# Reordered per-slot schedules on the tensor, scalar, vector and gpsimd engines, with the vector engine's softmax-sum share moved to another head group

A Trainium2 kernel in raw Bass, reviewed for correctness before it was run.

## The reference

~~~python
import numpy as np
import jax
import jax.numpy as jnp
def _softmax(x, axis=-1):
    return jax.nn.softmax(x, axis=axis)
def _gelu(x):
    return jax.nn.gelu(x, approximate=True)
def _silu(x):
    return jax.nn.silu(x)
def _sigmoid(x):
    return jax.nn.sigmoid(x)
def _layernorm(x, axis=-1, eps=1e-05):
    m = jnp.mean(x, axis=axis, keepdims=True)
    v = jnp.var(x, axis=axis, keepdims=True)
    return (x - m) / jnp.sqrt(v + eps)
def _scatter_add(tgt, idx, src, axis=0):
    return tgt.at[idx].add(src)
def _segment_sum(src, seg, n):
    return jax.ops.segment_sum(src, seg, n)
kernel_name = 'mk_xattn_ffn_d1_seqx_r4_ac5f2b'
def setup_inputs(seed: int=0):
    np.random.seed(seed)
    _w = jnp.asarray
    def _rec_inputs():
        import jax
        import jax.numpy as jnp
        _rk = jax.random.key(seed)
        x = -0.0002928 + 1 * jax.random.normal(jax.random.fold_in(_rk, 1), (128, 128, 256), jnp.float32)
        _lenS = 128 - jax.random.randint(jax.random.fold_in(_rk, 7), (128,), 0, max(1, 128 // 4) + 1, jnp.int32)
        _lenS2 = 128 - jax.random.randint(jax.random.fold_in(_rk, 8), (128,), 0, max(1, 128 // 4) + 1, jnp.int32)
        _ctx_1024P = jax.random.normal(jax.random.fold_in(_rk, 11), (128, 16, 256), jnp.float32)
        _ctx_1024c = jax.random.dirichlet(jax.random.fold_in(_rk, 511), 0.3 * jnp.ones((16,), jnp.float32), (128, 128))
        _ctx_1024t = jnp.einsum('bsk,bkd->bsd', _ctx_1024c, _ctx_1024P)
        _ctx_1024t = _ctx_1024t * jax.lax.rsqrt(jnp.mean(jnp.square(_ctx_1024t)) + 1e-12) * 0.953939
        ctx_1024 = -1.39393e-06 + 0.999914 * (_ctx_1024t + 0.3 * jax.random.normal(jax.random.fold_in(_rk, 611), (128, 128, 256), jnp.float32))
        return (x, ctx_1024)
    x, ctx_1024 = _rec_inputs()
    def _L0_xattn_setup():
        import jax, jax.numpy as jnp
        import numpy as np
        import math
        B, T, E, H = (2, 512, 256, 16)
        D = E // H
        key = jax.random.key(seed)
        ks = jax.random.split(key, 8)
        s = 1.0 / math.sqrt(E)
        return {'input': jax.random.normal(ks[0], (B, T, E), jnp.float32), 'encoded_features': jax.random.normal(ks[1], (B, T, E), jnp.float32), 'Wq': jax.random.normal(ks[2], (E, E), jnp.float32) * s, 'bq': jnp.zeros((E,), jnp.float32), 'Wkv': jax.random.normal(ks[3], (E, 2 * E), jnp.float32) * s, 'bkv': jnp.zeros((2 * E,), jnp.float32), 'Wo': jax.random.normal(ks[4], (E, E), jnp.float32) * s, 'bo': jnp.zeros((E,), jnp.float32)}
    _L0_xattn_all = _L0_xattn_setup()
    _L0_xattn_in = {k: v for k, v in _L0_xattn_all.items() if k in ('Wq', 'bq', 'Wkv', 'bkv', 'Wo', 'bo')}
    del _L0_xattn_all
    def _L0_ffn_setup():
        import jax, jax.numpy as jnp
        import numpy as np
        CAPACITY_RATIO = 0.75
        key = jax.random.key(seed)
        k1, k2, k3 = jax.random.split(key, 3)
        B, L, D = (4, 2048, 256)
        x = jax.random.normal(k1, (B, L, D), dtype=jnp.float32)
        w_router = jax.random.normal(k2, (D,), dtype=jnp.float32) * 0.02
        w_block = jax.random.normal(k3, (D, D), dtype=jnp.float32) * 0.02
        return {'x': x, 'w_router': w_router, 'w_block': w_block}
    _L0_ffn_all = _L0_ffn_setup()
    _L0_ffn_in = {k: v for k, v in _L0_ffn_all.items() if k in ('w_router', 'w_block')}
    del _L0_ffn_all
    return {'x': x, 'ctx_1024': ctx_1024, 'L0_xattn_Wq': _L0_xattn_in['Wq'], 'L0_xattn_bq': _L0_xattn_in['bq'], 'L0_xattn_Wkv': _L0_xattn_in['Wkv'], 'L0_xattn_bkv': _L0_xattn_in['bkv'], 'L0_xattn_Wo': _L0_xattn_in['Wo'], 'L0_xattn_bo': _L0_xattn_in['bo'], 'L0_ffn_w_router': _L0_ffn_in['w_router'], 'L0_ffn_w_block': _L0_ffn_in['w_block']}
def reference(x, ctx_1024, L0_xattn_Wq, L0_xattn_bq, L0_xattn_Wkv, L0_xattn_bkv, L0_xattn_Wo, L0_xattn_bo, L0_ffn_w_router, L0_ffn_w_block):
    import jax
    import jax.numpy as jnp
    def _L0_xattn_ref(input, encoded_features, Wq, bq, Wkv, bkv, Wo, bo):
        import jax, jax.numpy as jnp
        import numpy as np
        import math
        B, T, E, H = (2, 512, 256, 16)
        D = E // H
        b, tq, _ = input.shape
        tk = encoded_features.shape[1]
        q = (input @ Wq + bq).reshape(b, tq, H, D).transpose(0, 2, 1, 3)
        kv = (encoded_features @ Wkv + bkv).reshape(b, tk, 2, H, D).transpose(2, 0, 3, 1, 4)
        k, v = (kv[0], kv[1])
        scores = jnp.einsum('bhqd,bhkd->bhqk', q, k) / math.sqrt(D)
        attn = jax.nn.softmax(scores, axis=2)
        out = jnp.einsum('bhqk,bhkd->bhqd', attn, v)
        out = out.transpose(0, 2, 1, 3).reshape(b, tq, H * D)
        return out @ Wo + bo
    def _L0_ffn_ref(x, w_router, w_block):
        import jax, jax.numpy as jnp
        import numpy as np
        CAPACITY_RATIO = 0.75
        B, L, D = x.shape
        k = max(1, int(L * CAPACITY_RATIO))
        scores = jnp.einsum('bld,d->bl', x, w_router)
        _, top_idx = jax.lax.top_k(scores, k)
        selected = jnp.take_along_axis(x, top_idx[:, :, None], axis=1)
        processed = jax.nn.gelu(jnp.einsum('bkd,de->bke', selected, w_block))
        batch_idx = jnp.arange(B)[:, None]
        out = x.at[batch_idx, top_idx].set(processed)
        return out
    x = x + _L0_xattn_ref(_layernorm(x, axis=-1), ctx_1024, L0_xattn_Wq, L0_xattn_bq, L0_xattn_Wkv, L0_xattn_bkv, L0_xattn_Wo, L0_xattn_bo)
    x = x + _L0_ffn_ref(_layernorm(x, axis=-1), L0_ffn_w_router, L0_ffn_w_block)
    return x
_drawn_inputs = setup_inputs
def setup_inputs(seed=0):
    import zlib
    import numpy as np
    out = dict(_drawn_inputs(seed))
    spreads = {'L0_xattn_bq': (0.0, 0.1), 'L0_xattn_bkv': (0.0, 0.1), 'L0_xattn_bo': (0.0, 0.1)}
    factors = {}
    for name, (base, spread) in spreads.items():
        noise = np.random.default_rng([zlib.crc32(name.encode()), seed]).standard_normal(out[name].shape)
        drawn = base * np.exp(spread * noise) if base else spread * noise
        out[name] = jnp.asarray(drawn.astype(out[name].dtype))
    for name, factor in factors.items():
        out[name] = (out[name] * factor).astype(out[name].dtype)
    return out
~~~

## The kernel before

This version passed the check below.

~~~python
from contextlib import ExitStack
import concourse.bass as bass
from concourse import mybir
def cross_attention_routed_ffn(
    nc: bass.Bass,
    x: bass.AP,
    ctx_in: bass.AP,
    w_q: bass.AP,
    b_q: bass.AP,
    w_kv: bass.AP,
    b_kv: bass.AP,
    w_o: bass.AP,
    b_o: bass.AP,
    w_router: bass.AP,
    w_block: bass.AP,
    out: bass.AP,
):
    f32 = mybir.dt.float32
    f32r = mybir.dt.float32r
    ALU = mybir.AluOpType
    ACT = mybir.ActivationFunctionType
    AX = mybir.AxisListType
    B, T, E = x.shape
    H = 16
    D = E // H
    P = 128
    C = E // P
    J = 4
    KEEP = int(T * 0.75)
    DROP = T - KEEP
    EPS = 1e-5
    LOWEST = -3.4028234663852886e38
    SCALE = 1.0 / D ** 0.5
    assert T == P and E == C * P and B % 16 == 0 and DROP % 8 == 0
    BODY = 16
    GROUP = 8
    DVE_SUMS = 1
    ZW = E + 2
    ctx = ExitStack()
    with ctx:
        def sb(name, shape, dt=f32):
            return ctx.enter_context(nc.sbuf_tensor(name, shape, dt))
        def sem(name):
            return ctx.enter_context(nc.semaphore(name))
        x_sb = sb("x_sb", [P, 8, E])
        c_sb = sb("c_sb", [P, 8, E])
        xb_sb = sb("xb_sb", [P, 8, E])
        xhat = sb("xhat", [P, 2, E])
        t_hi = sb("t_hi", [P, 4, 2, C, 2 * T], f32r)
        t_lo = sb("t_lo", [P, 4, 2, C, 2 * T], f32r)
        q_raw = sb("q_raw", [P, C, 2, T])
        q_eo = sb("q_eo", [P, 2, C, 2, 2, T])
        k_sb = sb("k_sb", [P, 2, C, 2 * T])
        v_sb = sb("v_sb", [P, 2, E])
        v_pad = sb("v_pad", [P, 2, H // 2, 2, 2 * D])
        e_sb = sb("e_sb", [P, 2, J, C, 2, T])
        o_hi = sb("o_hi", [P, 2, E], f32r)
        o_lo = sb("o_lo", [P, 2, E], f32r)
        x1_sb = sb("x1_sb", [P, 4, E])
        y_sb = sb("y_sb", [P, 16, E])
        y_hi = sb("y_hi", [P, 2, E], f32r)
        y_lo = sb("y_lo", [P, 2, E], f32r)
        z_sb = sb("z_sb", [P, 16, ZW])
        s_sb = sb("s_sb", [P, 16, E])
        w_hi = {n: sb(f"w_{n}_hi", [P, C, ZW if n == "z" else E], f32r) for n in "qkvoz"}
        w_lo = {n: sb(f"w_{n}_lo", [P, C, ZW if n == "z" else E], f32r) for n in "qkvoz"}
        bq_sb = sb("bq_sb", [P, C])
        bk_sb = sb("bk_sb", [P, C])
        bv_sb = sb("bv_sb", [P, E])
        bo_sb = sb("bo_sb", [P, E])
        ident = sb("ident", [P, P])
        head_mask = sb("head_mask", [P, 2])
        eps_sb = sb("eps_sb", [P, 1])
        minus_half = sb("minus_half", [P, 1])
        st1 = sb("st1", [P, 2, 6])
        mv1 = sb("mv1", [P, 4, 2])
        ve1 = sb("ve1", [P, 4])
        rstd1 = sb("rstd1", [P, 4])
        st2 = sb("st2", [P, 2, 6])
        mv2 = sb("mv2", [P, 4, 2])
        ve2 = sb("ve2", [P, 4])
        rstd2 = sb("rstd2", [P, 4])
        neg_max = sb("neg_max", [P, 2, H])
        sums = sb("sums", [P, 2, H])
        recip = sb("recip", [P, 2, H])
        fence_sb = sb("fence_sb", [1, 3])
        cand = sb("cand", [GROUP, T])
        top8 = sb("top8", [GROUP, 8])
        keep_row = sb("keep_row", [GROUP, T])
        keep_col = sb("keep_col", [P, 2, GROUP])
        raw = e_sb[:, :, :, :, :, :].rearrange("p a b c d e -> p (a b c d e)")
        raw_w, at = {}, 0
        for n in "qkvoz":
            width = ZW if n == "z" else E
            raw_w[n] = raw[:, at:at + C * width].rearrange("p (c e) -> p c e", c=C)
            at += C * width
        ps_s = ctx.enter_context(nc.psum_tensor("ps_s", [P, J, C, 2, T], f32))
        ps_a = ctx.enter_context(nc.psum_tensor("ps_a", [P, 512], f32))
        ps_y = ctx.enter_context(nc.psum_tensor("ps_y", [P, 512], f32))
        ps_attn, ps_proj = ps_a[:, 0:E], ps_a[:, E:2 * E]
        ps_vy = ps_y[:, 0:E]
        ps_cand, ps_keep = ps_y[0:GROUP, E:E + T], ps_y[:, E + T:E + T + GROUP]
        ps_t = ctx.enter_context(nc.psum_tensor("ps_t", [P, 512], f32))
        ps_q = ctx.enter_context(nc.psum_tensor("ps_q", [P, 512], f32))
        x_in = [sem(f"x_in{i}") for i in range(8)]
        c_in = [sem(f"c_in{i}") for i in range(8)]
        stored = [sem(f"stored{i}") for i in range(4)]
        w_in = sem("w_in")
        const_ready = sem("const_ready")
        mask_step = sem("mask_step")
        v_pad_zero = sem("v_pad_zero")
        parity_ready = sem("parity_ready")
        head_mask_ready = sem("head_mask_ready")
        w_hi_ready = sem("w_hi_ready")
        w_lo_ready = sem("w_lo_ready")
        st1_ready, mv1_ready, ve1_ready, rstd1_ready = sem("st1_r"), sem("mv1_r"), sem("ve1_r"), sem("rstd1_r")
        st2_ready, mv2_ready, ve2_ready, rstd2_ready = sem("st2_r"), sem("mv2_r"), sem("ve2_r"), sem("rstd2_r")
        xhat_ready = sem("xhat_ready")
        xb_ready = sem("xb_ready")
        t_mm = sem("t_mm")
        t_hi_ready = sem("t_hi_ready")
        t_lo_ready = sem("t_lo_ready")
        q_mm = sem("q_mm")
        q_raw_ready = sem("q_raw_ready")
        q_eo_ready = sem("q_eo_ready")
        k_mm = sem("k_mm")
        k_ready = sem("k_ready")
        s_mm = [sem(f"s_mm{j}") for j in range(J)]
        max_ready = [sem(f"max_ready{j}") for j in range(J)]
        exp_ready = [sem(f"exp_ready{j}") for j in range(J)]
        sum_ready = sem("sum_ready")
        recip_ready = sem("recip_ready")
        v_mm = sem("v_mm")
        v_ready = sem("v_ready")
        v_pad_ready = sem("v_pad_ready")
        a_mm = sem("a_mm")
        o_hi_ready = sem("o_hi_ready")
        o_lo_ready = sem("o_lo_ready")
        o_mm = sem("o_mm")
        x1_ready = sem("x1_ready")
        y_ready = sem("y_ready")
        y_mm = sem("y_mm")
        y_hi_ready = sem("y_hi_ready")
        y_lo_ready = sem("y_lo_ready")
        z_mm = sem("z_mm")
        z_ready = sem("z_ready")
        s_ready = sem("s_ready")
        gelu_ready = sem("gelu_ready")
        d_ready = sem("d_ready")
        score_mm = sem("score_mm")
        cand_ready = sem("cand_ready")
        top_found = sem("top_found")
        top_dropped = sem("top_dropped")
        keep_row_ready = sem("keep_row_ready")
        keep_mm = sem("keep_mm")
        keep_col_ready = sem("keep_col_ready")
        final_ready = sem("final_ready")
        block = ctx.enter_context(nc.Block())
        class Slot:
            def __init__(self, eng, i, u, values):
                self.eng, self.i, self.u, self.values = eng, i, u, values
            def has(self, lag, count=1):
                if not isinstance(self.i, int):
                    return True
                b = BODY * self.i + self.u + lag
                return 0 <= b and b + count <= B
            def rows(self, dram, lag, count):
                b = self.u + lag
                view = dram.rearrange("(n b) t e -> n t b e", b=BODY)
                return view[self.i + b // BODY, :, b % BODY:b % BODY + count, :]
            def value(self, k):
                if isinstance(self.i, int):
                    assert BODY * self.i + k > 0
                    return min(BODY * self.i + k, B)
                assert BODY + k > 0
                if k not in self.values:
                    self.values[k] = self.eng.snap(self.i * BODY + k)
                return self.values[k]
            def upto(self, lag):
                return self.value(self.u + lag + 1)
            def dma(self, lag, per):
                return (self.u + lag) % 16 // per
            def landed(self, lag):
                return self.value((self.u + lag) // 16 * 16 + 16)
        def run(eng, slot, first, last):
            n = B // BODY
            for u in range(first, BODY):
                slot(Slot(eng, 0, u, {}))
            with eng.Fori(1, n - 1) as i:
                values = {}
                for u in range(BODY):
                    slot(Slot(eng, i, u, values))
            for u in range(last - (n - 1) * BODY):
                slot(Slot(eng, n - 1, u, {}))
        def group_at(s, phase, lag):
            return s.u % GROUP == phase and s.has(-lag, GROUP)
        FIRST, LAST = -6, B + 10
        @block.sync
        def _(sp):
            for n, src in (("q", w_q), ("k", w_kv[:, 0:E]), ("v", w_kv[:, E:2 * E]), ("o", w_o)):
                sp.dma_start(raw_w[n], src.rearrange("(c p) e -> p c e", p=P)).then_inc(w_in, 16)
            sp.dma_start(raw_w["z"][:, :, 0:E], w_block.rearrange("(c p) e -> p c e", p=P)).then_inc(w_in, 16)
            with nc.allow_non_contiguous_dma(reason="vectors of 256 elements, once"):
                sp.dma_start(raw_w["z"][:, :, E:E + 1], w_router.rearrange("(c p a) -> p c a", p=P, a=1)).then_inc(w_in, 16)
                sp.dma_start(bq_sb[:, :], b_q.rearrange("(c p) -> p c", p=P)).then_inc(w_in, 16)
                sp.dma_start(bk_sb[:, :], b_kv[0:E].rearrange("(c p) -> p c", p=P)).then_inc(w_in, 16)
            sp.dma_start(bv_sb[:, :], b_kv[E:2 * E].rearrange("(a e) -> a e", a=1).to_broadcast([P, E])).then_inc(w_in, 16)
            sp.dma_start(bo_sb[:, :], b_o.rearrange("(a e) -> a e", a=1).to_broadcast([P, E])).then_inc(w_in, 16)
            def slot(s):
                if s.u % 2 == 0 and s.has(10):
                    if s.has(3):
                        sp.wait_ge(xhat_ready, s.upto(3))
                    if s.has(3):
                        sp.wait_ge(xb_ready, s.upto(3))
                    if s.has(3):
                        sp.wait_ge(t_mm, s.upto(3))
                    r = (s.u + 10) % 8
                    n = ((s.u + 10) // 2) % 8
                    sp.dma_start(x_sb[:, r:r + 2, :], s.rows(x, 10, 2)).then_inc(x_in[n], 16)
                    sp.dma_start(c_sb[:, r:r + 2, :], s.rows(ctx_in, 10, 2)).then_inc(c_in[n], 16)
                for phase, lag in ((0, 16), (2, 14)):
                    if s.u % GROUP == phase and s.has(-lag, 4):
                        sp.wait_ge(final_ready, s.upto(3 - lag))
                        r = (s.u - lag) % 16
                        sp.dma_start(s.rows(out, -lag, 4),
                                     s_sb[:, r:r + 4, :]).then_inc(stored[(r // 4) % 4], 16)
            run(sp, slot, -10, LAST + 3)
            for n in range(4):
                sp.wait_ge(stored[n], B)
        @block.tensor
        def _(pe):
            pe.wait_ge(const_ready, 1)
            pe.wait_ge(w_hi_ready, 1)
            pe.wait_ge(w_lo_ready, 1)
            def three_terms(dst, lhs, rhs):
                terms = [(a, b) for a, b in ((0, 0), (1, 0), (0, 1))]
                for c in range(C):
                    for n, (a, b) in enumerate(terms):
                        last = nc.tensor.matmul(dst, lhs(a, c), rhs(b, c), start=(c == 0 and n == 0),
                                                stop=(c == C - 1 and n == len(terms) - 1))
                return last
            def scores(s, j):
                if not s.has(0):
                    return
                r2, h = (s.u // 2) % 2, s.u % 2
                if j == 0 and h == 0:
                    pe.wait_ge(q_eo_ready, s.upto(1))
                    pe.wait_ge(k_ready, s.upto(1))
                if s.has(-1):
                    pe.wait_ge(exp_ready[j], s.upto(-1))
                rows = slice(32 * j, 32 * j + 32)
                for c in range(C):
                    mm = nc.tensor.matmul(ps_s[:, j, c, :, :], k_sb[rows, r2, c, h * T:(h + 1) * T],
                                          q_eo[rows, r2, c, h, :, :], start=True, stop=True)
                mm.then_inc(s_mm[j], 1)
            def transpose_inputs(s):
                if not s.has(4):
                    return
                pe.wait_ge(xhat_ready, s.upto(4))
                if s.u % 2 == 0:
                    pe.wait_ge(c_in[s.dma(4, 2)], s.landed(4))
                if s.has(3):
                    pe.wait_ge(t_lo_ready, s.upto(3))
                if s.has(-4):
                    pe.wait_ge(z_ready, s.upto(-4))
                for kind in range(2):
                    for c in range(C):
                        src = (xhat[:, s.u % 2, c * P:(c + 1) * P] if kind == 0
                               else c_sb[:, (s.u + 4) % 8, c * P:(c + 1) * P])
                        n = kind * C + c
                        mm = nc.tensor.transpose(ps_t[:, n * T:(n + 1) * T], src, ident[:, :])
                mm.then_inc(t_mm, 1)
            def values(s):
                if not s.has(0):
                    return
                if s.has(-3):
                    pe.wait_ge(y_lo_ready, s.upto(-3))
                if group_at(s, 3, 11):
                    pe.wait_ge(cand_ready, s.upto(-4))
                if group_at(s, 6, 14):
                    pe.wait_ge(keep_col_ready, s.upto(-7))
                pair, h = (s.u // 2) % 4, s.u % 2
                three_terms(ps_vy,
                            lambda a, c: (t_hi, t_lo)[a][:, pair, 1, c, h * T:(h + 1) * T],
                            lambda a, c: (w_hi, w_lo)[a]["v"][:, c, :]).then_inc(v_mm, 1)
            def block_product(s):
                if not s.has(-3):
                    return
                pe.wait_ge(y_lo_ready, s.upto(-3))
                pe.wait_ge(t_lo_ready, s.upto(4))
                three_terms(ps_t[:, 0:ZW],
                            lambda a, c: (y_hi, y_lo)[a][:, (s.u - 3) % 2, c * T:(c + 1) * T],
                            lambda a, c: (w_hi, w_lo)[a]["z"][:, c, :]).then_inc(z_mm, 1)
            def attention(s):
                if not s.has(-1):
                    return
                r = (s.u - 1) % 2
                pe.wait_ge(v_pad_ready, s.upto(-1))
                if s.has(-2):
                    pe.wait_ge(x1_ready, s.upto(-2))
                for c in range(C):
                    for par in range(2):
                        for j in range(J):
                            mm = nc.tensor.matmul(ps_attn[32 * j:32 * j + 32, c * T:(c + 1) * T],
                                                  v_pad[:, r, c * J + j, par, :], e_sb[:, r, j, c, par, :],
                                                  start=(par == 0), stop=(par == 1))
                mm.then_inc(a_mm, 1)
            def queries_or_keys(s):
                kind, lag = (0, 3) if s.u % 2 == 1 else (1, 2)
                if not s.has(lag):
                    return
                pair = ((s.u + lag) // 2) % 4
                if kind == 0:
                    pe.wait_ge(t_lo_ready, s.upto(4))
                    if s.has(2):
                        pe.wait_ge(k_ready, s.upto(2))
                else:
                    pe.wait_ge(q_raw_ready, s.upto(3))
                w = "qk"[kind]
                for m in range(C):
                    mm = three_terms(ps_q[:, m * 2 * T:(m + 1) * 2 * T],
                                     lambda a, c: (w_hi, w_lo)[a][w][:, c, m * P:(m + 1) * P],
                                     lambda a, c: (t_hi, t_lo)[a][:, pair, kind, c, :])
                mm.then_inc((q_mm, k_mm)[kind], 2)
            def projection(s):
                if not s.has(-1):
                    return
                pe.wait_ge(o_lo_ready, s.upto(-1))
                three_terms(ps_proj,
                            lambda a, c: (o_hi, o_lo)[a][:, (s.u - 1) % 2, c * T:(c + 1) * T],
                            lambda a, c: (w_hi, w_lo)[a]["o"][:, c, :]).then_inc(o_mm, 1)
            def transpose_y(s):
                if not s.has(-2):
                    return
                pe.wait_ge(y_ready, s.upto(-2))
                pe.wait_ge(v_ready, s.upto(0))
                for c in range(C):
                    mm = nc.tensor.transpose(ps_vy[:, c * T:(c + 1) * T], y_sb[:, (s.u - 2) % 16, c * P:(c + 1) * P], ident[:, :])
                mm.then_inc(y_mm, 1)
            def router(s):
                if group_at(s, 2, 10):
                    pe.wait_ge(z_ready, s.upto(-3))
                    pe.wait_ge(v_ready, s.upto(0))
                    r = (s.u - 10) % 16
                    nc.tensor.transpose(ps_cand, z_sb[:, r:r + GROUP, E], ident[:, :]).then_inc(score_mm, 8)
                if group_at(s, 5, 13):
                    pe.wait_ge(keep_row_ready, s.upto(-6))
                    pe.wait_ge(v_ready, s.upto(0))
                    nc.tensor.transpose(ps_keep, keep_row[:, :], ident[0:GROUP, 0:GROUP]).then_inc(keep_mm, 8)
            def slot(s):
                scores(s, 0)
                transpose_inputs(s)
                scores(s, 1)
                values(s)
                scores(s, 2)
                block_product(s)
                attention(s)
                scores(s, 3)
                queries_or_keys(s)
                router(s)
                transpose_y(s)
                projection(s)
            run(pe, slot, FIRST, LAST)
        @block.scalar
        def _(act):
            act.wait_ge(w_in, 160)
            act.wait_ge(const_ready, 1)
            for n in "qkvoz":
                last = nc.scalar.copy(w_hi[n][:, :, :], raw_w[n])
            last.then_inc(w_hi_ready, 1)
            act.wait_ge(w_lo_ready, 1)
            def exps(s, j):
                if not s.has(0):
                    return
                r = s.u % 2
                act.wait_ge(max_ready[j], s.upto(0))
                if j == 0:
                    if s.has(-2):
                        act.wait_ge(a_mm, s.upto(-2))
                    if s.has(-2):
                        act.wait_ge(recip_ready, s.upto(-2))
                for c in range(C):
                    for par in range(2):
                        h = c * 2 * J + 2 * j + par
                        extra = {} if j < DVE_SUMS else {"accum_out": sums[:, r, h:h + 1]}
                        last = nc.scalar.activation(e_sb[:, r, j, c, par, :], ps_s[:, j, c, par, :], ACT.Exp,
                                                    bias=neg_max[:, r, h:h + 1], **extra)
                last.then_inc(exp_ready[j], 1)
            def y_high(s):
                if s.has(-3):
                    act.wait_ge(y_mm, s.upto(-3))
                    if s.has(-5):
                        act.wait_ge(z_mm, s.upto(-5))
                    nc.scalar.copy(y_hi[:, (s.u - 3) % 2, :], ps_vy).then_inc(y_hi_ready, 1)
            def inputs_high(s):
                if s.has(4):
                    act.wait_ge(t_mm, s.upto(4))
                    if s.has(-4):
                        act.wait_ge(v_mm, s.upto(-4))
                    pair, h = ((s.u + 4) // 2) % 4, s.u % 2
                    nc.scalar.copy(t_hi[:, pair, :, :, h * T:(h + 1) * T].rearrange("p k c t -> p (k c) t"),
                                   ps_t[:, :].rearrange("p (n t) -> p n t", t=T)).then_inc(t_hi_ready, 1)
            def keys(s):
                if s.u % 2 == 1 and s.has(1):
                    act.wait_ge(k_mm, s.upto(2))
                    if s.has(-2):
                        act.wait_ge(s_mm[J - 1], s.upto(-2))
                    for c in range(C):
                        last = nc.scalar.activation(k_sb[:, ((s.u + 1) // 2) % 2, c, :], ps_q[:, c * 2 * T:(c + 1) * 2 * T],
                                                    ACT.Identity, bias=bk_sb[:, c:c + 1])
                    last.then_inc(k_ready, 2)
            def attention_high(s):
                if s.has(-1):
                    act.wait_ge(a_mm, s.upto(-1))
                    if s.has(-3):
                        act.wait_ge(o_mm, s.upto(-3))
                    nc.scalar.copy(o_hi[:, (s.u - 1) % 2, :], ps_attn).then_inc(o_hi_ready, 1)
            def product_copy(s):
                if s.has(-3):
                    act.wait_ge(z_mm, s.upto(-3))
                    if s.has(-16):
                        act.wait_ge(final_ready, s.upto(-16))
                    nc.scalar.copy(z_sb[:, (s.u - 3) % 16, :], ps_t[:, 0:ZW]).then_inc(z_ready, 1)
            def gelu(s):
                if group_at(s, 3, 11):
                    act.wait_ge(z_ready, s.upto(-4))
                    r = (s.u - 11) % 16
                    z = z_sb[:, r:r + GROUP, 0:E]
                    nc.scalar.activation(z, z, ACT.Gelu_apprx_tanh).then_inc(gelu_ready, 8)
            def slot(s):
                y_high(s)
                keys(s)
                inputs_high(s)
                if group_at(s, 3, 11):
                    gelu(s)
                    attention_high(s)
                    exps(s, 0)
                    exps(s, 1)
                    exps(s, 2)
                    product_copy(s)
                    exps(s, 3)
                else:
                    exps(s, 0)
                    exps(s, 1)
                    exps(s, 2)
                    attention_high(s)
                    product_copy(s)
                    exps(s, 3)
            run(act, slot, FIRST, LAST)
        @block.vector
        def _(dve):
            nc.vector.memset(v_pad[:, :, :, :, :], 0.0).then_inc(v_pad_zero, 1)
            dve.wait_ge(const_ready, 1)
            nc.vector.tensor_reduce(head_mask[:, :], ident[:, :].rearrange("p (g q d) -> p q g d", q=2, d=D), AX.XY,
                                    ALU.add).then_inc(parity_ready, 1)
            dve.wait_ge(parity_ready, 1)
            nc.vector.tensor_scalar(head_mask[:, :], head_mask[:, :], SCALE, None, ALU.mult).then_inc(head_mask_ready, 1)
            dve.wait_ge(w_hi_ready, 1)
            for n in "qkvoz":
                last = nc.vector.tensor_tensor(w_lo[n][:, :, :], raw_w[n], w_hi[n][:, :, :].bitcast(f32), ALU.subtract)
            last.then_inc(w_lo_ready, 1)
            def maxima(s, j):
                if not s.has(0):
                    return
                dve.wait_ge(s_mm[j], s.upto(0))
                nc.vector.tensor_reduce(neg_max[:, s.u % 2, :].rearrange("p (c j q) -> p j c q", c=C, j=J)[:, j, :, :],
                                        ps_s[:, j, :, :, :], AX.X, ALU.max, negate=True).then_inc(max_ready[j], 1)
            def residual(s):
                if s.has(-2):
                    dve.wait_ge(o_mm, s.upto(-2))
                    dve.wait_ge(xb_ready, s.upto(-2))
                    if s.has(-6):
                        dve.wait_ge(s_ready, s.upto(-6))
                    nc.vector.tensor_tensor(x1_sb[:, (s.u - 2) % 4, :], ps_proj, xb_sb[:, (s.u - 2) % 8, :],
                                            ALU.add).then_inc(x1_ready, 1)
            def stats2(s):
                if s.has(-2):
                    dve.wait_ge(x1_ready, s.upto(-2))
                    nc.vector.bn_stats(st2[:, (s.u - 2) % 2, :], x1_sb[:, (s.u - 2) % 4, :]).then_inc(st2_ready, 1)
            def aggregate2(s):
                if s.has(-2):
                    dve.wait_ge(st2_ready, s.upto(-2))
                    fence(1)
                    nc.vector.bn_aggr(mv2[:, (s.u - 2) % 4, :], st2[:, (s.u - 2) % 2, :]).then_inc(mv2_ready, 1)
            def norm2(s):
                if s.has(-2):
                    r = (s.u - 2) % 4
                    dve.wait_ge(rstd2_ready, s.upto(-2))
                    if s.has(-16):
                        dve.wait_ge(d_ready, s.upto(-16))
                    if s.has(-16):
                        dve.wait_ge(s_ready, s.upto(-16))
                    nc.vector.tensor_scalar(y_sb[:, (s.u - 2) % 16, :], x1_sb[:, r, :], mv2[:, r, 0:1], rstd2[:, r:r + 1],
                                            ALU.subtract, ALU.mult).then_inc(y_ready, 1)
            def stats1(s):
                if s.has(6):
                    if s.u % 2 == 0:
                        dve.wait_ge(x_in[s.dma(6, 2)], s.landed(6))
                    nc.vector.bn_stats(st1[:, s.u % 2, :], x_sb[:, (s.u + 6) % 8, :]).then_inc(st1_ready, 1)
            def aggregate1(s):
                if s.has(6):
                    dve.wait_ge(st1_ready, s.upto(6))
                    fence(0)
                    nc.vector.bn_aggr(mv1[:, (s.u + 6) % 4, :], st1[:, s.u % 2, :]).then_inc(mv1_ready, 1)
            def norm1(s):
                if s.has(5):
                    r = (s.u + 5) % 4
                    dve.wait_ge(rstd1_ready, s.upto(5))
                    if s.has(3):
                        dve.wait_ge(t_mm, s.upto(3))
                    nc.vector.tensor_scalar(xhat[:, (s.u + 5) % 2, :], x_sb[:, (s.u + 5) % 8, :], mv1[:, r, 0:1],
                                            rstd1[:, r:r + 1], ALU.subtract, ALU.mult).then_inc(xhat_ready, 1)
            def inverse_sums(s):
                if s.has(-1):
                    dve.wait_ge(exp_ready[J - 1], s.upto(-1))
                    dve.wait_ge(sum_ready, s.upto(-1))
                    if s.has(-3):
                        dve.wait_ge(v_pad_ready, s.upto(-3))
                    nc.vector.reciprocal(recip[:, (s.u - 1) % 2, :], sums[:, (s.u - 1) % 2, :]).then_inc(recip_ready, 1)
            def dve_sums(s):
                if s.has(0):
                    dve.wait_ge(exp_ready[DVE_SUMS - 1], s.upto(0))
                    nc.vector.tensor_reduce(
                        sums[:, s.u % 2, :].rearrange("p (c j q) -> p j c q", c=C, j=J)[:, 0:DVE_SUMS, :, :],
                        e_sb[:, s.u % 2, 0:DVE_SUMS, :, :, :], AX.X, ALU.add).then_inc(sum_ready, 1)
            def inputs_low(s):
                if s.has(4):
                    pair, h = ((s.u + 4) // 2) % 4, s.u % 2
                    dve.wait_ge(t_hi_ready, s.upto(4))
                    part = (slice(None), pair, slice(None), slice(None), slice(h * T, (h + 1) * T))
                    nc.vector.tensor_tensor(t_lo[part].rearrange("p k c t -> p (k c) t"),
                                            ps_t[:, :].rearrange("p (n t) -> p n t", t=T),
                                            t_hi[part].rearrange("p k c t -> p (k c) t").bitcast(f32),
                                            ALU.subtract).then_inc(t_lo_ready, 1)
            def y_low(s):
                if s.has(-3):
                    dve.wait_ge(y_hi_ready, s.upto(-3))
                    nc.vector.tensor_tensor(y_lo[:, (s.u - 3) % 2, :], ps_vy, y_hi[:, (s.u - 3) % 2, :].bitcast(f32),
                                            ALU.subtract).then_inc(y_lo_ready, 1)
            def attention_low(s):
                if s.has(-1):
                    dve.wait_ge(o_hi_ready, s.upto(-1))
                    nc.vector.tensor_tensor(o_lo[:, (s.u - 1) % 2, :], ps_attn, o_hi[:, (s.u - 1) % 2, :].bitcast(f32),
                                            ALU.subtract).then_inc(o_lo_ready, 1)
            def queries(s):
                if s.u % 2 == 0 and s.has(2):
                    dve.wait_ge(q_mm, s.upto(3))
                    if s.has(1):
                        dve.wait_ge(q_eo_ready, s.upto(1))
                    nc.vector.tensor_tensor(q_raw[:, :, :, :].rearrange("p c b t -> p c (b t)"),
                                            ps_q[:, :].rearrange("p (c t) -> p c t", c=C),
                                            bq_sb[:, :].rearrange("p (c a) -> p c a", a=1).to_broadcast([P, C, 2 * T]),
                                            ALU.add).then_inc(q_raw_ready, 2)
            def values(s):
                if s.has(0):
                    dve.wait_ge(v_mm, s.upto(0))
                    if s.has(-2):
                        dve.wait_ge(v_pad_ready, s.upto(-2))
                    nc.vector.tensor_tensor(v_sb[:, s.u % 2, :], ps_vy, bv_sb[:, :], ALU.add).then_inc(v_ready, 1)
            def fence(n):
                nc.vector.memset(fence_sb[:, n:n + 1], 0.0)
            def router(s, part):
                phase, lag = s.u % GROUP, s.u % GROUP + GROUP
                if phase not in (3, 4, 5, 6) or not s.has(-lag, GROUP):
                    return
                step = 4 * (phase - 3) + part
                if step == 0:
                    dve.wait_ge(score_mm, s.upto(7 - lag))
                    nc.vector.tensor_scalar(cand[:, :], ps_cand[:, ::-1], -1.0, None, ALU.mult).then_inc(cand_ready, 8)
                elif step <= 8:
                    rnd, replace = divmod(step - 1, 2)
                    if replace:
                        dve.wait_ge(top_found, s.upto(2 * rnd + 1 - lag))
                        fence(2)
                        nc.vector.match_replace(cand[:, :], top8[:, :], cand[:, :], LOWEST).then_inc(top_dropped, 2)
                    else:
                        if rnd == 0:
                            dve.wait_ge(cand_ready, s.upto(7 - lag))
                        else:
                            dve.wait_ge(top_dropped, s.upto(2 * rnd - 1 - lag))
                        fence(2)
                        nc.vector.max(top8[:, :], cand[:, :]).then_inc(top_found, 2)
                elif step == 9:
                    dve.wait_ge(top_dropped, s.upto(7 - lag))
                    if s.has(-1 - lag):
                        dve.wait_ge(keep_mm, s.upto(-1 - lag))
                    nc.vector.tensor_scalar(keep_row[:, ::-1], cand[:, :], LOWEST, None, ALU.is_gt).then_inc(keep_row_ready, 8)
                elif step == 12:
                    dve.wait_ge(keep_mm, s.upto(7 - lag))
                    nc.vector.tensor_copy(keep_col[:, ((s.u - lag) // 8) % 2, :], ps_keep).then_inc(keep_col_ready, 8)
            def final(s):
                for phase, lag in ((6, 14), (7, 13), (0, 12), (1, 11)):
                    if s.u % GROUP == phase and s.has(-lag, 2):
                        dve.wait_ge(d_ready, s.upto(1 - lag))
                        if phase == 6:
                            dve.wait_ge(keep_col_ready, s.upto(7 - lag))
                        for b in range(2):
                            k = s.u - lag + b
                            nc.vector.scalar_tensor_tensor(s_sb[:, k % 16, :], z_sb[:, k % 16, 0:E],
                                                           keep_col[:, (k // 8) % 2, k % 8:k % 8 + 1], s_sb[:, k % 16, :],
                                                           ALU.mult, ALU.add).then_inc(final_ready, 1)
            def slot(s):
                residual(s)
                inverse_sums(s)
                y_low(s)
                router(s, 0)
                stats2(s)
                maxima(s, 0)
                aggregate2(s)
                inputs_low(s)
                maxima(s, 1)
                router(s, 1)
                values(s)
                norm1(s)
                maxima(s, 2)
                norm2(s)
                router(s, 2)
                stats1(s)
                queries(s)
                aggregate1(s)
                router(s, 3)
                attention_low(s)
                maxima(s, 3)
                dve_sums(s)
                final(s)
            run(dve, slot, FIRST, LAST)
        @block.gpsimd
        def _(pool):
            nc.gpsimd.memset(ident[:, :], 0.0).then_inc(mask_step, 1)
            nc.gpsimd.memset(eps_sb[:, :], EPS).then_inc(mask_step, 1)
            nc.gpsimd.memset(minus_half[:, :], -0.5).then_inc(mask_step, 1)
            nc.gpsimd.memset(raw_w["z"][:, :, E + 1:E + 2], 0.0).then_inc(mask_step, 1)
            pool.wait_ge(mask_step, 4)
            nc.gpsimd.affine_select(out=ident[:, :], in_=ident[:, :], compare_op=ALU.not_equal, fill=1.0, base=0,
                                    pattern=[[-1, P]], channel_multiplier=1).then_inc(const_ready, 1)
            pool.wait_ge(w_in, 160)
            pool.wait_ge(head_mask_ready, 1)
            pool.wait_ge(v_pad_zero, 1)
            def rstd(s, lag, mv, ve, dst, mv_ready, ve_ready, ready):
                r = (s.u + lag) % 4
                pool.wait_ge(mv_ready, s.upto(lag))
                nc.gpsimd.tensor_tensor(ve[:, r:r + 1], mv[:, r, 1:2], eps_sb[:, :], ALU.add).then_inc(ve_ready, 1)
                pool.wait_ge(ve_ready, s.upto(lag))
                nc.gpsimd.tensor_tensor(dst[:, r:r + 1], ve[:, r:r + 1], minus_half[:, :], ALU.pow).then_inc(ready, 1)
            def values_over_sums(s):
                if s.has(-1):
                    r = (s.u - 1) % 2
                    pool.wait_ge(recip_ready, s.upto(-1))
                    pool.wait_ge(v_ready, s.upto(-1))
                    if s.has(-3):
                        pool.wait_ge(a_mm, s.upto(-3))
                    for par in range(2):
                        src = v_sb[:, r, :].rearrange("p (g q d) -> p g q d", q=2, d=D)[:, :, par, :]
                        rec = recip[:, r, :].rearrange("p (g q a) -> p g q a", q=2, a=1)[:, :, par, :]
                        last = nc.gpsimd.tensor_tensor(v_pad[:, r, :, par, par * D:(par + 1) * D], src,
                                                       rec.to_broadcast([P, H // 2, D]), ALU.mult)
                    last.then_inc(v_pad_ready, 1)
            def residual_sum(s):
                if s.has(-3):
                    pool.wait_ge(y_ready, s.upto(-3))
                    if (s.u - 3) % 4 == 0 and s.has(-19):
                        pool.wait_ge(stored[s.dma(-19, 4)], s.landed(-19))
                    nc.gpsimd.tensor_tensor(s_sb[:, (s.u - 3) % 16, :], x1_sb[:, (s.u - 3) % 4, :], y_sb[:, (s.u - 3) % 16, :],
                                            ALU.add).then_inc(s_ready, 1)
            def queries_even_odd(s):
                if s.u % 2 == 0 and s.has(2):
                    pool.wait_ge(q_raw_ready, s.upto(3))
                    if s.has(-1):
                        pool.wait_ge(s_mm[J - 1], s.upto(-1))
                    for par in range(2):
                        last = nc.gpsimd.tensor_tensor(q_eo[:, ((s.u + 2) // 2) % 2, :, :, par, :], q_raw[:, :, :, :],
                                                       head_mask[:, par:par + 1].rearrange("p (a b c) -> p a b c", a=1, b=1).to_broadcast([P, C, 2, T]),
                                                       ALU.mult)
                    last.then_inc(q_eo_ready, 2)
            def input_and_bias(s):
                if s.has(3):
                    if s.u % 2 == 1:
                        pool.wait_ge(x_in[s.dma(3, 2)], s.landed(3))
                    if s.has(-5):
                        pool.wait_ge(x1_ready, s.upto(-5))
                    nc.gpsimd.tensor_tensor(xb_sb[:, (s.u + 3) % 8, :], x_sb[:, (s.u + 3) % 8, :], bo_sb[:, :],
                                            ALU.add).then_inc(xb_ready, 1)
            def gelu_minus_y(s):
                for phase, lag in ((4, 12), (5, 11), (6, 10), (7, 9)):
                    if s.u % GROUP == phase and s.has(-lag, 2):
                        pool.wait_ge(gelu_ready, s.upto(-phase - 1))
                        for b in range(2):
                            k = (s.u - lag + b) % 16
                            nc.gpsimd.tensor_tensor(z_sb[:, k, 0:E], z_sb[:, k, 0:E], y_sb[:, k, :], ALU.subtract).then_inc(d_ready, 1)
            def slot(s):
                values_over_sums(s)
                residual_sum(s)
                if s.has(-2):
                    rstd(s, -2, mv2, ve2, rstd2, mv2_ready, ve2_ready, rstd2_ready)
                gelu_minus_y(s)
                input_and_bias(s)
                if s.has(6):
                    rstd(s, 6, mv1, ve1, rstd1, mv1_ready, ve1_ready, rstd1_ready)
                queries_even_odd(s)
            run(pool, slot, FIRST, LAST)
_INS = ["x", "ctx_1024", "L0_xattn_Wq", "L0_xattn_bq", "L0_xattn_Wkv", "L0_xattn_bkv", "L0_xattn_Wo", "L0_xattn_bo",
        "L0_ffn_w_router", "L0_ffn_w_block"]
def kernel(**inputs):
    import numpy as _np
    import concourse.bacc as _bacc
    from concourse import mybir as _mybir
    from concourse.bass_utils import run_bass_kernel_spmd as _run
    nc = _bacc.Bacc("TRN2", target_bir_lowering=False, num_devices=1)
    arrays, args = {}, []
    for name in _INS:
        a = _np.ascontiguousarray(inputs[name])
        arrays[f"in_{name}"] = a
        args.append(nc.dram_tensor(f"in_{name}", a.shape, _mybir.dt.from_np(a.dtype), kind="ExternalInput").ap())
    shape = inputs["x"].shape
    args.append(nc.dram_tensor("out", shape, _mybir.dt.float32, kind="ExternalOutput").ap())
    cross_attention_routed_ffn(nc, *args)
    r = _run(nc, [arrays], core_ids=[0])
    return r.results[0]["out"]
~~~

## The change

The change retunes the software pipeline of the cross-attention and routed-FFN kernel. Each engine's work within a slot is put in a new order so that waits fall later and engines idle less. The eleven router steps get explicit positions among the vector engine's other work. The vector engine now sums the exponentials of head group 1 instead of group 0, and the scalar engine accumulates the other three.

~~~diff
--- before.py
+++ after.py
@@ -350,17 +350,17 @@
             def slot(s):
                 scores(s, 0)
                 transpose_inputs(s)
                 scores(s, 1)
-                values(s)
                 scores(s, 2)
-                block_product(s)
                 attention(s)
                 scores(s, 3)
+                values(s)
+                block_product(s)
                 queries_or_keys(s)
+                projection(s)
                 router(s)
                 transpose_y(s)
-                projection(s)
             run(pe, slot, FIRST, LAST)
         @block.scalar
         def _(act):
             act.wait_ge(w_in, 160)
@@ -373,17 +373,15 @@
                 if not s.has(0):
                     return
                 r = s.u % 2
                 act.wait_ge(max_ready[j], s.upto(0))
-                if j == 0:
-                    if s.has(-2):
-                        act.wait_ge(a_mm, s.upto(-2))
-                    if s.has(-2):
-                        act.wait_ge(recip_ready, s.upto(-2))
+                if j == 0 and s.has(-2):
+                    act.wait_ge(a_mm, s.upto(-2))
+                    act.wait_ge(recip_ready, s.upto(-2))
                 for c in range(C):
                     for par in range(2):
                         h = c * 2 * J + 2 * j + par
-                        extra = {} if j < DVE_SUMS else {"accum_out": sums[:, r, h:h + 1]}
+                        extra = {} if j == DVE_SUMS else {"accum_out": sums[:, r, h:h + 1]}
                         last = nc.scalar.activation(e_sb[:, r, j, c, par, :], ps_s[:, j, c, par, :], ACT.Exp,
                                                     bias=neg_max[:, r, h:h + 1], **extra)
                 last.then_inc(exp_ready[j], 1)
             def y_high(s):
@@ -427,26 +425,25 @@
                     r = (s.u - 11) % 16
                     z = z_sb[:, r:r + GROUP, 0:E]
                     nc.scalar.activation(z, z, ACT.Gelu_apprx_tanh).then_inc(gelu_ready, 8)
             def slot(s):
+                keys(s)
                 y_high(s)
-                keys(s)
                 inputs_high(s)
-                if group_at(s, 3, 11):
-                    gelu(s)
+                exps(s, 0)
+                if s.u % GROUP != 3:
                     attention_high(s)
-                    exps(s, 0)
                     exps(s, 1)
                     exps(s, 2)
                     product_copy(s)
                     exps(s, 3)
                 else:
-                    exps(s, 0)
                     exps(s, 1)
+                    attention_high(s)
                     exps(s, 2)
-                    attention_high(s)
+                    exps(s, 3)
                     product_copy(s)
-                    exps(s, 3)
+                    gelu(s)
             run(act, slot, FIRST, LAST)
         @block.vector
         def _(dve):
             nc.vector.memset(v_pad[:, :, :, :, :], 0.0).then_inc(v_pad_zero, 1)
@@ -518,12 +515,12 @@
                         dve.wait_ge(v_pad_ready, s.upto(-3))
                     nc.vector.reciprocal(recip[:, (s.u - 1) % 2, :], sums[:, (s.u - 1) % 2, :]).then_inc(recip_ready, 1)
             def dve_sums(s):
                 if s.has(0):
-                    dve.wait_ge(exp_ready[DVE_SUMS - 1], s.upto(0))
+                    dve.wait_ge(exp_ready[DVE_SUMS], s.upto(0))
                     nc.vector.tensor_reduce(
-                        sums[:, s.u % 2, :].rearrange("p (c j q) -> p j c q", c=C, j=J)[:, 0:DVE_SUMS, :, :],
-                        e_sb[:, s.u % 2, 0:DVE_SUMS, :, :, :], AX.X, ALU.add).then_inc(sum_ready, 1)
+                        sums[:, s.u % 2, :].rearrange("p (c j q) -> p j c q", c=C, j=J)[:, DVE_SUMS, :, :],
+                        e_sb[:, s.u % 2, DVE_SUMS, :, :, :], AX.X, ALU.add).then_inc(sum_ready, 1)
             def inputs_low(s):
                 if s.has(4):
                     pair, h = ((s.u + 4) // 2) % 4, s.u % 2
                     dve.wait_ge(t_hi_ready, s.upto(4))
@@ -558,13 +555,13 @@
                         dve.wait_ge(v_pad_ready, s.upto(-2))
                     nc.vector.tensor_tensor(v_sb[:, s.u % 2, :], ps_vy, bv_sb[:, :], ALU.add).then_inc(v_ready, 1)
             def fence(n):
                 nc.vector.memset(fence_sb[:, n:n + 1], 0.0)
-            def router(s, part):
-                phase, lag = s.u % GROUP, s.u % GROUP + GROUP
-                if phase not in (3, 4, 5, 6) or not s.has(-lag, GROUP):
-                    return
-                step = 4 * (phase - 3) + part
+            def router(s, step):
+                phase = (3, 3, 3, 3, 4, 4, 4, 4, 5, 5, 6)[step]
+                lag = phase + GROUP
+                if not group_at(s, phase, lag):
+                    return
                 if step == 0:
                     dve.wait_ge(score_mm, s.upto(7 - lag))
                     nc.vector.tensor_scalar(cand[:, :], ps_cand[:, ::-1], -1.0, None, ALU.mult).then_inc(cand_ready, 8)
                 elif step <= 8:
@@ -584,9 +581,9 @@
                     dve.wait_ge(top_dropped, s.upto(7 - lag))
                     if s.has(-1 - lag):
                         dve.wait_ge(keep_mm, s.upto(-1 - lag))
                     nc.vector.tensor_scalar(keep_row[:, ::-1], cand[:, :], LOWEST, None, ALU.is_gt).then_inc(keep_row_ready, 8)
-                elif step == 12:
+                elif step == 10:
                     dve.wait_ge(keep_mm, s.upto(7 - lag))
                     nc.vector.tensor_copy(keep_col[:, ((s.u - lag) // 8) % 2, :], ps_keep).then_inc(keep_col_ready, 8)
             def final(s):
                 for phase, lag in ((6, 14), (7, 13), (0, 12), (1, 11)):
@@ -599,31 +596,38 @@
                             nc.vector.scalar_tensor_tensor(s_sb[:, k % 16, :], z_sb[:, k % 16, 0:E],
                                                            keep_col[:, (k // 8) % 2, k % 8:k % 8 + 1], s_sb[:, k % 16, :],
                                                            ALU.mult, ALU.add).then_inc(final_ready, 1)
             def slot(s):
+                router(s, 10)
+                stats1(s)
+                router(s, 0)
+                queries(s)
+                router(s, 4)
+                router(s, 1)
+                inverse_sums(s)
+                maxima(s, 0)
                 residual(s)
-                inverse_sums(s)
+                norm1(s)
+                router(s, 2)
+                maxima(s, 1)
+                aggregate1(s)
+                router(s, 5)
+                router(s, 3)
+                stats2(s)
+                maxima(s, 2)
+                router(s, 6)
+                router(s, 8)
                 y_low(s)
-                router(s, 0)
-                stats2(s)
-                maxima(s, 0)
                 aggregate2(s)
                 inputs_low(s)
-                maxima(s, 1)
-                router(s, 1)
+                maxima(s, 3)
                 values(s)
-                norm1(s)
-                maxima(s, 2)
+                router(s, 9)
                 norm2(s)
-                router(s, 2)
-                stats1(s)
-                queries(s)
-                aggregate1(s)
-                router(s, 3)
                 attention_low(s)
-                maxima(s, 3)
+                final(s)
                 dve_sums(s)
-                final(s)
+                router(s, 7)
             run(dve, slot, FIRST, LAST)
         @block.gpsimd
         def _(pool):
             nc.gpsimd.memset(ident[:, :], 0.0).then_inc(mask_step, 1)
@@ -687,17 +691,17 @@
                         for b in range(2):
                             k = (s.u - lag + b) % 16
                             nc.gpsimd.tensor_tensor(z_sb[:, k, 0:E], z_sb[:, k, 0:E], y_sb[:, k, :], ALU.subtract).then_inc(d_ready, 1)
             def slot(s):
+                residual_sum(s)
                 values_over_sums(s)
-                residual_sum(s)
+                input_and_bias(s)
+                queries_even_odd(s)
                 if s.has(-2):
                     rstd(s, -2, mv2, ve2, rstd2, mv2_ready, ve2_ready, rstd2_ready)
                 gelu_minus_y(s)
-                input_and_bias(s)
                 if s.has(6):
                     rstd(s, 6, mv1, ve1, rstd1, mv1_ready, ve1_ready, rstd1_ready)
-                queries_even_odd(s)
             run(pool, slot, FIRST, LAST)
 _INS = ["x", "ctx_1024", "L0_xattn_Wq", "L0_xattn_bq", "L0_xattn_Wkv", "L0_xattn_bkv", "L0_xattn_Wo", "L0_xattn_bo",
         "L0_ffn_w_router", "L0_ffn_w_block"]
 def kernel(**inputs):
~~~

## The check

The check is the build for the chip, then a run in the instruction-level simulator with its race detector on. The run must end, and the outputs must be finite and agree with the reference within bounds. The ways it can end:

A. it passes
B. a data race: two accesses to the same memory (SBUF, PSUM or DRAM) that nothing orders, a PSUM bank conflict among them
C. a semaphore race: a wait that different increments can meet, or an increment or clear that is not ordered with a wait and can change what the wait sees
D. deadlock or hang: instructions wait on each other for ever, whether the build finds the cycle, the simulator stops, or the run times out
E. NaN or inf turns up in an output or on the way
F. wrong values: finite, but they differ from the reference by more than the check allows
G. a read of memory that was never written or still holds another tile's data, or an access out of bounds
H. the build refuses the kernel: no space, an operand or instruction that the hardware rules do not allow, or a check of the builder such as low-precision accumulation
I. the chip stops the program with an error

## The review, before the run

Write t for a slot. Every wait still carries its old lag. The question is which orderings came only from program order within an engine and are now gone.

**Deadlock.** Traced for slot t:
- PE `attention` needs `v_pad_ready` (pool t, after DVE `inverse_sums` t) and `x1_ready` (DVE `residual` t). Of this slot's maxima, at most `maxima(s, 0)` comes before either, and PE has already fed it.
- PE `values` needs `y_low` t, which sits behind `maxima` 0 to 2 only. `maxima(s, 3)` needs `scores(s, 3)`, which precedes `values`.
- `projection` needs `attention_low`. That sits behind DVE `values` and `norm2`, and pool's `rstd2` runs after `aggregate2`.
- Router steps 0 and 10 need PE slot t-1 only.

No cycle found.

**Router counts.** Phase 3 runs steps 0,1,2,3, phase 4 runs 4,5,6,7, phase 5 runs 8,9 and phase 6 runs 10. Each is in ascending order within the new slot. `top_found` and `top_dropped` still rise by 2 four times per group, and the waits equal base + 2(rnd+1) and base + 2·rnd. Safe.

**Sums.** Columns h = 8c + 2j + par with j = 1 are written by DVE and the rest by `accum_out`. The reduction has shapes [P,C,2,T] to [P,C,2]. `exp_ready[1]` guards the read and `sum_ready` guards `inverse_sums`. Reuse is held by `recip_ready` at lag -2. Safe.

**SBUF rings.**
- `xhat` is held by `t_mm`, and `x1_sb` by `s_ready` at lag -6.
- `q_eo` and `k_sb` are held by `s_mm[3]`, and `v_pad` by `a_mm` at lag -3.
- `z_sb` is held by `final_ready`, and `gelu` still waits for `z_ready`.
- `st1` and `mv1` reuse is ordered through `rstd1_ready`.

All safe.

**PSUM banks.**
- `ps_s` has one bank per j, serialised PE, DVE, ACT, PE.
- `ps_t` and `ps_q` remain serial.
- In `ps_a`, `attention` waits for `x1_ready` and `projection` for `o_lo_ready`, so it remains serial.

**The `ps_y` bank deserves the least trust.** `ps_vy` (columns 0–255), `ps_cand` (partitions 0–7, columns 256–383) and `ps_keep` (128 partitions, 8 columns) share one 2 KiB bank. The Trainium skill, "PSUM — Partial Sum Buffer", says two engines in the same bank and quadrant at once collide, even at disjoint columns and even read against read.

Previously DVE ran `y_low(s)` and then `router(s, 0)`, which held both step 0 and the `keep_col` step. `y_low` waits for `y_hi_ready`, which needs `y_mm`. Hence both bank reads came after PE `transpose_y` of slot t-1 and after ACT `y_high` of slot t. PE `values` then waited for `cand_ready` or `keep_col_ready`, so the bank had one user at a time.

Now `router(s, 10)` opens the slot, `router(s, 0)` is third, and `y_low` comes much later. At phase 6:
- Step 10 waits only for `keep_mm`, attached to PE's `ps_keep` transpose in slot t-1.
- The very next PE instructions are `transpose_y`, two transposes into `ps_vy`. Their waits, `y_ready` and `v_ready` of slot t-1, are normally met already.
- DVE `tensor_copy(keep_col..., ps_keep)` therefore reads the bank with no order against those writes, in all four quadrants.
- ACT `y_high` waits for `y_mm` and `z_mm`, never for `keep_col_ready`, so its read of `ps_vy` is unordered with the copy too.

Phase 3 repeats this: step 0 waits for `score_mm`, which PE posts just before `transpose_y`, and reads `ps_cand` in quadrant 0. Between DVE `norm2` of t-1 and these reads, no wait depends on `y_mm`: `attention_low`, `final`, `dve_sums` and `stats1` wait on other things.

The overlap is likely in time as well. DVE wakes on `keep_mm` exactly when PE starts the two transposes. The bytes are disjoint, so values would come out right if bank sharing were ignored. That is the main way this could still pass.

Chances: A 0.15, B 0.76, C 0.01, D 0.03, E 0.01, F 0.01, G 0.01, H 0.01, I 0.01.

Forecast: B.

## The result

The version failed with a data race.

~~~text
PsumBankConflict: PSUM bank conflict (core 0): DVE READ(ps_y) and the earlier PE WRITE(ps_y) both use PSUM bank 5, partitions 0-31, and nothing orders them: the earlier instruction is PE instruction #669 and engine DVE is only synchronized with PE instructions through #667. Two engines may not access one 2048-byte PSUM bank within the same 32-partition quadrant at the same time, reads included and whether or not their bytes overlap (here partitions 0-127 on PE and 0-7 on DVE): the bank is one single-ported RAM per partition and the hardware does not arbitrate. On trn2 the NEFF runs to completion and NRT reports TRAINIUM_NC_ERROR_TYPE_PSUM_COLLISION (NRT_EXEC_COMPLETED_WITH_ERR, code 1004), a colliding read can return corrupted data and a colliding Activation or DVE write is mostly dropped; measured for every pairing of a PE write, an Activation read or write and a DVE read or write in one block, clean across quadrants and across banks. Order the two with a semaphore wait, or put them on different banks. (neuron-cc's scheduler fences such pairs, in a pass concourse does not run; Tile serializes the accesses to each PSUM bank.)
Prior Instruction I-1145 :  PE Matmult out=[dt.float32@ps_y_set+128:[[512, 128], [1, 128]]] in=[dt.float32@ident_set:[[128, 128], [1, 128]], dt.float32@y_sb_set+2176:[[4096, 128], [1, 128]]] start_tensor_calc=True stop_tensor_calc=True is_transpose=True tile_size=(128, 128) tile_position=(0, 0)  update:S[y_mm]++1
Current Instruction I-6413 : DVE TensorScalarPtr out=[dt.float32@cand_set:[[128, 8], [1, 128]]] in=[dt.float32@ps_y_set+383:[[512, 8], [-1, 128]], -1] op0=AluOpType.mult reverse0=False op1=AluOpType.bypass reverse1=False apply_transpose=False is_tensor_scalar_addr=False is_scalar_tensor_tensor=False is_tensor_tensor_scan=False negate_second_output=False  update:S[cand_ready]+=8
~~~

## The repair

A later version passed the same check. Against the failing version:

~~~diff
--- before.py
+++ after.py
@@ -597,33 +597,33 @@
                                                            keep_col[:, (k // 8) % 2, k % 8:k % 8 + 1], s_sb[:, k % 16, :],
                                                            ALU.mult, ALU.add).then_inc(final_ready, 1)
             def slot(s):
-                router(s, 10)
                 stats1(s)
-                router(s, 0)
                 queries(s)
                 router(s, 4)
-                router(s, 1)
                 inverse_sums(s)
                 maxima(s, 0)
                 residual(s)
                 norm1(s)
-                router(s, 2)
                 maxima(s, 1)
+                router(s, 5)
                 aggregate1(s)
-                router(s, 5)
-                router(s, 3)
                 stats2(s)
                 maxima(s, 2)
                 router(s, 6)
                 router(s, 8)
                 y_low(s)
+                router(s, 0)
+                router(s, 10)
+                router(s, 1)
                 aggregate2(s)
                 inputs_low(s)
                 maxima(s, 3)
+                router(s, 2)
                 values(s)
                 router(s, 9)
                 norm2(s)
                 attention_low(s)
+                router(s, 3)
                 final(s)
                 dve_sums(s)
                 router(s, 7)
~~~

## Which parts matter

Each of these was run through the same check:

- only the part of the repair at lines 600 to 605 (from `router(s, 10)`) of the failing version: deadlocked ("DeadlockException: Deadlock detected! / simulate(): machine quiescent with 26 timeline(s) still parked — deadlock: /   core 0 I-107: parked on SemWait { wait: SyncWait { sync_type: semaphore, id: 137, ant_name: Some("xb_ready"), wait_mode: sem_ge_imm, wait_value: Some(16), wait_reg: None }, receive_overhead_ns: 0 }")
- the repair without its part at lines 610 to 614 (from `router(s, 2)`) of the failing version: deadlocked ("DeadlockException: Deadlock detected! / simulate(): machine quiescent with 24 timeline(s) still parked — deadlock: /   core 0 I-107: parked on SemWait { wait: SyncWait { sync_type: semaphore, id: 137, ant_name: Some("xb_ready"), wait_mode: sem_ge_imm, wait_value: Some(16), wait_reg: None }, receive_overhead_ns: 0 }")
- the repair without its part at lines 620 to 620 (from `aggregate2(s)`) of the failing version: deadlocked ("DeadlockException: Deadlock detected! / simulate(): machine quiescent with 21 timeline(s) still parked — deadlock: /   core 0 I-107: parked on SemWait { wait: SyncWait { sync_type: semaphore, id: 137, ant_name: Some("xb_ready"), wait_mode: sem_ge_imm, wait_value: Some(16), wait_reg: None }, receive_overhead_ns: 0 }")
- the repair without its part at lines 623 to 623 (from `values(s)`) of the failing version: deadlocked ("DeadlockException: Deadlock detected! / simulate(): machine quiescent with 9 timeline(s) still parked — deadlock: /   core 0 I-107: parked on SemWait { wait: SyncWait { sync_type: semaphore, id: 137, ant_name: Some("xb_ready"), wait_mode: sem_ge_imm, wait_value: Some(16), wait_reg: None }, receive_overhead_ns: 0 }")
- the repair without its part at lines 627 to 627 (from `final(s)`) of the failing version: deadlocked ("DeadlockException: Deadlock detected! / simulate(): machine quiescent with 7 timeline(s) still parked — deadlock: /   core 0 I-107: parked on SemWait { wait: SyncWait { sync_type: semaphore, id: 137, ant_name: Some("xb_ready"), wait_mode: sem_ge_imm, wait_value: Some(16), wait_reg: None }, receive_overhead_ns: 0 }")
- only the part of the repair at lines 610 to 614 (from `router(s, 2)`) of the failing version: failed with a data race, as before

## Why

**The fault.** `ps_y` fills one 2 KiB bank. It holds `ps_vy` (columns 0–255), `ps_cand` (`ps_y[0:GROUP, E:E + T]`, columns 256–383) and `ps_keep` (8 further columns). The bytes are disjoint, but the bank is shared.

In a slot with `u % 8 == 2`, PE runs `router(s)`, a transpose into `ps_cand` that increments `score_mm`. `transpose_y(s)` follows at once, with two transposes into `ps_vy`. In the next slot DVE reads `ps_cand` at step 0, after only `dve.wait_ge(score_mm, s.upto(7 - lag))`.

Nothing in the changed DVE order waits for `transpose_y` before that read. `router(s, 0)` comes third, after `router(s, 10)`, which does nothing at phase 3, and `stats1(s)`. `y_low(s)`, whose wait does cover `transpose_y`, comes much later.

**The numbers.** The printed PE write reads `y_sb_set+2176`, and 2176 = 8·256 + 128. That is ring entry 8, c = 1, which fits u = 10 in the first body.

Counting PE matmuls and transposes from 1:
- slots -4 to -1 give 4 + 16 + 16 + 16 = 52;
- slots 0, 1 and 2 give 30, 52 and 54, for 188;
- slots 3 to 9 give 60 each, for 608;
- slot 10 gives 58 before the router transpose, for 666.

So the router transpose is #667 and `transpose_y` is #668 and #669. These are the tool's numbers: DVE is synchronised through #667 and the conflict is with #669. The DVE read starts at +383 with step -1 over 8 partitions, which is `ps_cand[:, ::-1]`, step 0 in slot 11.

In the earlier version `y_low(s)` ran first. It waits for `y_hi_ready`. ACT `y_high` increments that only after `act.wait_ge(y_mm, s.upto(-3))`, and that `y_mm` is posted by the second transpose of `transpose_y`, which is #669 in the failing version's order. The order came from program order after that wait.

**The repair.** Putting `router(s, 0)` and `router(s, 10)` after `y_low(s)` restores this chain: `transpose_y`, `y_high`, `y_low`, router read. PE's next write to the bank, `values(s)`, waits for `cand_ready` or `keep_col_ready`. This is a cure by semaphores, not a way of hiding the conflict from the check.

Steps 1, 2 and 3 are not the cause but must move as well, because each waits on the step before it. The runs show this:
- Lines 600–605 alone delete steps 0, 1 and 10. Step 2 in slot 11 then waits for `top_found` ≥ 2, which the deleted step 1 would supply; the other steps that post `top_found` come after step 2.
- Without 610–614, the old step 2 stands before step 1 in DVE's code. It waits for an increment from step 1, which DVE has yet to reach.
- Without 620, steps 0, 1 and 10 are missing, and step 2 waits as in the first case.
- Without 623, step 2 is missing. Step 3 waits for `top_dropped` ≥ 2.
- Without 627, step 3 is missing. Step 4 in slot 12 waits for `top_found` ≥ 4 and only 2 have come.

The printed park on `xb_ready` ≥ 16 is the sync engine in slot 12, waiting for pool's `input_and_bias`. It is a follower, not the origin. The stuck DVE waits above are derived from the code, since the message does not print them.

Lines 610–614 alone still race, because they leave `router(s, 0)` where it was. They also move `router(s, 5)` ahead of `aggregate1(s)`. No run isolates that move, and the code shows no link to the bank.

The repair leaves the changed softmax share and the changed PE, ACT and pool orders as they are, so none of them had to be undone.

**Not settled.** The message names only the `ps_cand` read. By the code, step 10's copy of `ps_keep` has the same gap against `transpose_y`, as do both reads against ACT's `y_high`. The run stopped before showing either, and a repair that moves only one of the two steps was not run.

## On a chip

It can do harm on a chip whenever the read and the transposes overlap in time: the hardware does not arbitrate, the run can end with status 1004, and the DVE read can return corrupted router scores and so a wrong kept set. This rests on the tool message and on the Trainium skill's "PSUM — Partial Sum Buffer", which measured such collisions even at disjoint columns.

## The review in hindsight

The forecast was right, and so was its cause. The deciding step was to ask what the old order of `y_low(s)` before `router(s, 0)` had guaranteed, and then to find that in the new order "no wait depends on `y_mm`" before the reads. The tool's conflict is its phase 3 case: `score_mm` posted just before `transpose_y`, then the read of `ps_cand` in quadrant 0.

It led with phase 6 and added "Phase 3 repeats this". Step 0 first runs in slot 11 and step 10 first runs in slot 14, so phase 3 is reached first, and it is the one the tool reported. Counting the first active slot of each step would have shown that.

## What to carry to other kernels

When instructions are reordered within one engine, list what each moved instruction inherited from waits that used to stand before it, and check that its own waits and those now standing before it still cover that. For PSUM, do this per bank and quadrant: a semaphore on the producer of the bytes being read says nothing about the next write to other columns of the same bank. When moving one step of a chain whose steps wait on each other within one in-order engine, check that each later step still stands after its supplier, since a step whose wait comes before its supplier in that engine's order, or whose supplier is left out, deadlocks.
